# A change to a kernel

A Trainium2 kernel in raw Bass. Each change is traced through the code before it is run; then its result is given, and at the end why.

## The inputs

From the reference program:

~~~python
kernel_name = 'mk_xattn_ffn_d2_seqx_r4_e4d80d'
~~~

The reference program's inputs, by name, type and shape:

~~~text
x: float32 [2, 1024, 256]
ctx_768: float32 [2, 77, 192]
mask_BxS2_bk0: bool [2, 77]
L0_xattn_Wq: float32 [256, 256]
L0_xattn_bq: float32 [256]
L0_xattn_Wk: float32 [192, 256]
L0_xattn_bk: float32 [256]
L0_xattn_Wv: float32 [192, 256]
L0_xattn_bv: float32 [256]
L0_xattn_Wo: float32 [256, 256]
L0_xattn_bo: float32 [256]
L0_ffn_W1: float32 [1024, 256]
L0_ffn_b1: float32 [1024]
L0_ffn_W2: float32 [256, 1024]
L0_ffn_b2: float32 [256]
L1_xattn_ln_x_g: float32 [192]
L1_xattn_ln_x_b: float32 [192]
L1_xattn_ln_l_g: float32 [256]
L1_xattn_ln_l_b: float32 [256]
L1_xattn_qn_g: float32 [64]
L1_xattn_kn_g: float32 [64]
L1_xattn_Wq: float32 [256, 256]
L1_xattn_Wkv: float32 [512, 192]
L1_xattn_Wlkv: float32 [512, 256]
L1_xattn_Wo: float32 [256, 256]
L1_xattn_bo: float32 [256]
L1_ffn_gate_w: float32 [8, 256]
L1_ffn_gate_b: float32 [8]
L1_ffn_w1: float32 [8, 256, 1024]
L1_ffn_b1: float32 [8, 1024]
L1_ffn_w3: float32 [8, 256, 1024]
L1_ffn_b3: float32 [8, 1024]
L1_ffn_w2: float32 [8, 512, 256]
L1_ffn_b2: float32 [8, 256]
L1_ffn_sw1: float32 [256, 1024]
L1_ffn_sb1: float32 [1024]
L1_ffn_sw3: float32 [256, 1024]
L1_ffn_sb3: float32 [1024]
L1_ffn_sw2: float32 [512, 256]
L1_ffn_sb2: float32 [256]
~~~

## The kernel

This version passes the check below. Parts that the changes do not touch are left out, as marked.

~~~python
import concourse.bass as bass
from concourse import mybir
from contextlib import ExitStack
import numpy as np
_INS = ['x', 'ctx_768', 'mask_BxS2_bk0', 'L0_xattn_Wq', 'L0_xattn_bq', 'L0_xattn_Wk', 'L0_xattn_bk', 'L0_xattn_Wv',
        'L0_xattn_bv', 'L0_xattn_Wo', 'L0_xattn_bo', 'L0_ffn_W1', 'L0_ffn_b1', 'L0_ffn_W2', 'L0_ffn_b2',
        'L1_xattn_ln_x_g', 'L1_xattn_ln_x_b', 'L1_xattn_ln_l_g', 'L1_xattn_ln_l_b', 'L1_xattn_qn_g', 'L1_xattn_kn_g',
        'L1_xattn_Wq', 'L1_xattn_Wkv', 'L1_xattn_Wlkv', 'L1_xattn_Wo', 'L1_xattn_bo', 'L1_ffn_gate_w', 'L1_ffn_gate_b',
        'L1_ffn_w1', 'L1_ffn_b1', 'L1_ffn_w3', 'L1_ffn_b3', 'L1_ffn_w2', 'L1_ffn_b2', 'L1_ffn_sw1', 'L1_ffn_sb1',
        'L1_ffn_sw3', 'L1_ffn_sb3', 'L1_ffn_sw2', 'L1_ffn_sb2']
class Chain:
    def __init__(self, eng, sem):
        self.eng, self.sem, self.base, self.n, self.at, self.per = eng, sem, 0, 0, None, 0
    def loop(self, at, per):
        self.at, self.per, self.n = at, per, 0
# ... lines 16 to 27 left out
def program(nc, ins, out):
    f32, bf16, i32, f32r = mybir.dt.float32, mybir.dt.bfloat16, mybir.dt.int32, mybir.dt.float32r
    ALU, ACT, AX = mybir.AluOpType, mybir.ActivationFunctionType, mybir.AxisListType
    P = 128
    B, S, D = ins['x'].shape
    SK, DC = ins['ctx_768'].shape[1:]
    T = B * S // P
    TB = S // P
    KC = D // P
    SKB = B * SK
    HID = ins['L0_ffn_W1'].shape[0]
    HC = HID // P
    DH = ins['L1_xattn_qn_g'].shape[0]
    NH = D // DH
# ... lines 42 to 44 left out
    I = I2 // 2
# ... lines 46 to 51 left out
    LN_EPS, RMS_EPS, QB, QEPS = 1e-5, 1e-8, 127.0, 1e-5
    MAGIC = 12582912.0
# ... lines 54 to 60 left out
    NB = 2 * I2 + D
    ctx = ExitStack()
    with ctx:
        ctx.enter_context(nc.allow_non_contiguous_dma(reason="short bias columns"))
        def sb(name, shape, dt=f32):
            return ctx.enter_context(nc.sbuf_tensor(name, shape, dt))
        def sem(name):
            return ctx.enter_context(nc.semaphore(name))
# ... lines 69 to 75 left out
        early.enter_context(nc.sbuf_tensor("early_rest", [P, SHARED_AT * WEXP - SPLIT], f32))
        split = lambda name: [early.enter_context(nc.sbuf_tensor(f"{name}{u}", [P, KW], f32r)) for u in range(B)]
        q_hi = split("q_hi")
        q_lo = split("q_lo")
        k_hl = split("k_hl")
# ... lines 81 to 83 left out
        aux = sb("aux", [P, 5376])
# ... lines 85 to 105 left out
        h_f = [scr.take(HID) for _ in range(2)]
        h_q = [scr.take(HID, dt=bf16) for _ in range(2)]
# ... lines 108 to 115 left out
        first = scr.at
# ... lines 117 to 144 left out
        xn = ax.take(4 * D, 4)
        xnT = ax.take(KC * 512, KC)
        xq = [ax.take(D, dt=bf16) for _ in range(2)]
# ... lines 148 to 164 left out
        bias_f = aux[:, 0:NB]
# ... lines 166 to 168 left out
        ones_b = sb("ones_b", [P, P], bf16)
        before = sb("before", [P, P], bf16)
        bias_b = sb("bias_b", [96, NB], bf16)
# ... lines 172 to 175 left out
        root_a, root_s, root_t, rstd = (sm.take(T * 2 * NH + 2 * NH) for _ in range(4))
# ... lines 177 to 183 left out
        qg, kg = cols[:, 14:15], cols[:, 15:16]
        wsum, wsc, winv = cols[:, 16:18], cols[:, 18:20], cols[:, 20:22]
        amax, aden, arow = cols[:, 22:24], cols[:, 24:26], cols[:, 26:28]
        hmax, hden, hrow = cols[:, 28:30], cols[:, 30:32], cols[:, 32:34]
        yden = cols[:, 34:36]
        maskc_u = sb("maskc_u", [SK, B], i32)
        mask_row = sb("mask_row", [1, SKB], bf16)
        mask_col = sb("mask_col", [SK, B])
        mx4, sums4 = sm.take(4), sm.take(4)
        mx8 = sm.take(TB)
        negm = sm.take(TB)
        p0T = xnT[:, 0, :]
        banks = ctx.enter_context(nc.psum_tensor("banks", [P, 8 * 512], f32))
        pb = [banks[:, n * 512:(n + 1) * 512] for n in range(8)]
# ... lines 198 to 213 left out
        hot = sb("hot", [96, SLOTS], bf16)
        eno_i = sb("eno_i", [P, 1], i32)
        eno, eno_sh = sb("eno", [P, 1]), sb("eno_sh", [P, 1])
        names = """ld_x ld_l0 ld_ffn ld_l1 ld_route ld_shared ld_e0 ld_mid ld_late ld_last const prep_full prep_free ctx_n w_abs
# ... lines 218 to 224 stand in the diff
            zero xdram scat
            """.split()
        s = {n: sem(n) for n in names}
        st_in = [sem(f"ym_in{u}") for u in range(2)]
# ... lines 229 to 235 left out
        NLD = {}
# ... lines 237 to 241 left out
        def _(sp):
            def load(dst, src, to):
                sp.dma_start(dst, src).then_inc(s[to], 16)
                NLD[to] = NLD.get(to, 0) + 16
            load(l0_wq[:], W['L0_xattn_Wq'].rearrange("(c p) n -> p c n", p=P), 'ld_l0')
            load(ctx_sb[0:SK], W['ctx_768'].rearrange("b k c -> k b c"), 'ld_l0')
            for dst, w in ((l0_wk, 'L0_xattn_Wk'), (l0_wv, 'L0_xattn_Wv')):
                load(dst[:, 0, :], W[w][0:P, :], 'ld_l0')
                load(dst[0:DCR, 1, :], W[w][P:DC, :], 'ld_l0')
            load(l0_wo[:], W['L0_xattn_Wo'].rearrange("(c p) n -> p c n", p=P), 'ld_l0')
            for dst, w in ((bk0, 'L0_xattn_bk'), (bv0, 'L0_xattn_bv'), (bq0, 'L0_xattn_bq')):
                load(dst, W[w].rearrange("(c p) -> p c", p=P), 'ld_l0')
# ... lines 254 to 259 left out
            for dst, w in ((lg, 'L1_xattn_ln_l_g'), (lb, 'L1_xattn_ln_l_b')):
                load(dst, W[w].rearrange("(c p) -> p c", p=P), 'ld_l1')
            for dst, w in ((xg, 'L1_xattn_ln_x_g'), (xb, 'L1_xattn_ln_x_b')):
                load(dst[:, 0:1], W[w][0:P].rearrange("(p a) -> p a", a=1), 'ld_l1')
                load(dst[0:DCR, 1:2], W[w][P:DC].rearrange("(p a) -> p a", a=1), 'ld_l1')
            for dst, w in ((qg, 'L1_xattn_qn_g'), (kg, 'L1_xattn_kn_g')):
                for r in range(0, P, DH):
                    load(dst[r:r + DH], W[w].rearrange("(p a) -> p a", a=1), 'ld_l1')
# ... lines 268 to 305 left out
            sp.wait_ge(s['r_bias'], 1)
            def tiles(k, n, src, dst):
                def turn(t, u, first):
                    if not first:
                        sp.wait_ge(m[k]['xinT_full'], t - 1)
                    sp.dma_start(x_in[u], src[bass.ds(t * P, P), :]).then_inc(m_x[k][u], 16)
                def store(t, u):
# ... lines 313 to 315 left out
                    sp.dma_start(dst[bass.ds(t * P, P), :], y_sb[u]).then_inc(m_st[k][u], 16)
                turn(0, 0, True)
                turn(1, 1, True)
                with sp.Fori(0, (n - 2) // 2) as i:
# ... lines 320 to 340 left out
        def _(pool):
# ... lines 342 to 345 left out
            g.memset(ones_b[:], 1.0)
# ... lines 347 to 350 left out
            link(g.affine_select(out=before[:], in_=ones_b[:], compare_op=ALU.is_gt, fill=0.0, base=0,
                                 pattern=[[1, P]], channel_multiplier=-1))
            link(g.memset(mv[:], 1.0))
            link(g.memset(ctxT[:], 0.0))
            link(g.memset(woT[:], 0.0))
# ... lines 356 to 366 stand in the diff
                                x_sb[:, bass.ds(t, 1), :].rearrange("p a d -> p (a d)"),
                                bo1_all[:], ALU.add).then_inc(s['l_bo'], 1)
            pool.wait_ge(s['l_bo'], T)
            pool.wait_ge(s['l_free'], 1)
            g.memset(bias_f, 0.0).then_inc(s['r_zero'], 1)
            for u in range(2):
                link(g.memset(k_hl[u][:, S + SK:KW].bitcast(f32), 0.0))
                link(g.memset(k_hi[u][DH:DA, 0:S + SK].bitcast(f32), 1.0))
                link(g.memset(vh[u][:, :, DH:DA], 1.0))
            def head(n, h, b):
                if n is not None:
                    pool.wait_ge(s['a_o'], n - 1)
                pool.wait_ge(s['a_hi'], 5 if n is None and b == 0 else 10 if n is None else n * 5 + 5)
                col = h * DH + 2 * D
                g.tensor_copy(vh[b][:, 0:TB, 0:DH], qkv[:, b * TB:(b + 1) * TB, bass.ds(col, DH)])
                g.tensor_copy(vh[b][0:SK, TB, 0:DH], ckv[0:SK, b, bass.ds(h * DH + D, DH)]).then_inc(s['a_v'], 1)
# ... lines 383 to 399 stand in the diff
                                 pattern=[[1, E], [-1, E]], channel_multiplier=0))
            g.iota(slot_no[:], pattern=[[1, SLOTS]], base=0, channel_multiplier=0,
                   allow_small_or_imprecise_dtypes=True).then_inc(s['r_table'], 1)
            pool.wait_ge(s['zero'], 16 * SLOTS)
            for t in range(T):
                pool.wait_ge(s['r_x'], t + 1)
                g.tensor_copy(xm[:, t, :], xn[:, t % 4, :]).then_inc(s['r_xm'], 1)
            def folded(dst, src):
                n = E // 2
                while n > 1:
                    link(g.tensor_tensor(src[:, :, 0:n], src[:, :, 0:n], src[:, :, n:2 * n], ALU.add))
                    n //= 2
                link(g.tensor_tensor(dst.unsqueeze(2), src[:, :, 0:1], src[:, :, 1:2], ALU.add))
            pool.wait_ge(s['r_start'], 1)
            link(g.tensor_tensor(row[:], pos[:, 0:T, :], tstart.unsqueeze(1).to_broadcast([P, T, E]), ALU.add))
# ... lines 415 to 424 left out
            def routed(e):
                at = e * WEXP
                for off, w, c in ((OFF1, W['L1_ffn_w1'], KC), (OFF3, W['L1_ffn_w3'], KC), (OFF2, W['L1_ffn_w2'], IC)):
                    n = w.shape[-1]
# ... lines 429 to 435 left out
            def pick(dst, t, sem):
                g.tensor_copy(dst[0:96, :], hot[:, bass.ds(t, 1)].to_broadcast([96, P])).then_inc(m[1][sem], 1)
# ... lines 438 to 463 left out
        def _(pe):
            mm = nc.tensor.matmul
# ... lines 466 to 475 left out
            pe.wait_ge(s['ld_l0'], NLD['ld_l0'])
# ... lines 477 to 509 left out
            def turn_w1(kc):
                pe.wait_ge(s['f_pre'], 1)
# ... lines 512 to 515 left out
            def turn_w2(half):
                pe.wait_ge(s['f_pre'], 2)
# ... lines 518 to 523 left out
            def turn_wq():
                pe.wait_ge(s['ld_l1'], NLD['ld_l1'])
# ... lines 526 to 566 left out
            def weights_sums():
                pe.wait_ge(s['w_abs'], 1)
                mm(pb[2][:, 510:512], ones[:], wsum, start=True, stop=True).then_inc(s['w_sum'], 1)
# ... lines 570 to 610 left out
            def ffn_in(t, u, first):
                pe.wait_ge(s['f_xq'], t + 1)
# ... lines 613 to 615 left out
                last.then_inc(s['f_xqT_full'], 1)
                pe.wait_ge(s['f_xqT'], t + 1)
                if not first:
                    pe.wait_ge(s['f_acc'], t - 1)
# ... lines 620 to 623 left out
                last.then_inc(s['f_h'], 1)
            def ffn_out(t, u):
                pe.wait_ge(s['f_hq'], t + 1)
# ... lines 627 to 629 left out
                last.then_inc(s['f_hqT_full'], 1)
                pe.wait_ge(s['f_hqT'], t + 1)
                pe.wait_ge(s['f_yout'], t)
                for hc in range(HC):
                    last = mm(pb[6][:, 0:D], h_qT[u][:, hc, :], w2T[:, hc, :], start=hc == 0, stop=hc == HC - 1)
                last.then_inc(s['f_y'], 1)
# ... lines 636 to 638 left out
            with pe.Fori(0, (T - 2) // 2) as i:
# ... lines 640 to 643 left out
            def proj_in(t, u):
                pe.wait_ge(s['l_xh'], t + 1)
                pe.wait_ge(s['l_xT'], t)
                for kc in range(KC):
                    last = tr(pb[0][:, kc * P:(kc + 1) * P], xn[:, u, kc * P:(kc + 1) * P], ident[:])
                last.then_inc(s['l_xT_full'], 1)
            def proj(t, u, first):
                pe.wait_ge(s['l_xT'], t + 1)
                if not first:
                    pe.wait_ge(s['l_qk'], t - 1)
                    pe.wait_ge(s['l_v'], t - 1)
                for o, a, n in ((pb[1 + 2 * u], 0, 2 * D), (pb[2 + 2 * u], 2 * D, D)):
                    for kc in range(KC):
                        last = mm(o[:, 0:n], xnT[:, kc, u * P:(u + 1) * P], wT[:, kc, a:a + n], start=kc == 0, stop=kc == KC - 1)
# ... lines 658 to 663 left out
            with pe.Fori(0, (T - 4) // 2) as i:
# ... lines 665 to 670 left out
            TP = pb[7]
            KTILES = [(c * P, P) for c in range(TB)] + [(S, SK)]
            NU = 2 * len(KTILES)
            flat = lambda v: v.rearrange("p a b -> p (a b)")
# ... lines 675 to 684 stand in the diff
                        last = tr(TP[:, j * P:(j + 1) * P], src[:, (k % 2) * 4 + j, :], ident[:])
# ... lines 686 to 699 stand in the diff
                    pe.wait_ge(s['a_negm'], n + 1)
                claim(use + half)
                for j in range(4):
                    last = mm(TP[DH:DA, j * P:(j + 1) * P], negm[:, half * 4 + j:half * 4 + j + 1], ident[:], start=True, stop=True)
                last.then_inc(s['t_full'], 1)
            def scores(n, b, q):
                c, half = divmod(q, 2)
                a, w = KTILES[c]
                if q >= 2 or not isinstance(n, int) or n > 0:
                    pe.wait_ge(s['a_p'], n * NU + (q - 1))
                cols = slice(half * 512, (half + 1) * 512)
                mm(pb[3 + q % 2][0:w, :], k_hl[b][:, a:a + w], q_hi[b][:, cols], start=True, stop=False)
                mm(pb[3 + q % 2][0:w, :], k_hi[b][0:DA, a:a + w], q_lo[b][0:DA, cols], start=False, stop=True)\
                    .then_inc(s['a_s_full'], 1)
            def values(n, b, q):
# ... lines 715 to 717 left out
                mm(pb[5 + half][0:DA, :], vh[b][0:w, c, :], pT[q % 3][0:w, :], start=c == 0,
                   stop=c == len(KTILES) - 1).then_inc(s['a_pv'], 1)
            def joined(n, h, use, b, t):
                if t == 0:
                    pe.wait_ge(s['a_o'], n + 1)
                claim(use + t)
                mm(TP[:, 0:D + 1], oT[b][0:DA, t * P:(t + 1) * P], flat(woT[0:DA, bass.ds(h, 1), :]), start=True, stop=True)\
                    .then_inc(s['t_full'], 1)
            def step(n, b, h_last, use, first, last):
                pe.wait_ge(s['t_free'], use)
                pe.wait_ge(s['a_khi'], n + 1)
                pe.wait_ge(s['a_v'], n + 1)
                out_at = use if last else use + 5
                minus_at = use + 5 if first else use + 5 + TB
                scores(n, b, 0)
                for q in range(NU):
                    if q + 1 < NU:
                        scores(n, b, q + 1)
                    if q == 0 and not first:
                        pe.wait_ge(s['a_o'], n)
                    values(n, b, q)
                    if q < 5 and not last:
                        turned(n + 1, use, 1 - b, q)
                    if 5 <= q < 5 + TB:
                        if not last:
                            maxima(n + 1, use, 1 - b, q - 5)
                        if not first:
                            joined(n - 1, h_last, out_at, 1 - b, q - 5)
                    if q in (15, 16) and not last:
                        minus(n + 1, minus_at, q - 15)
# ... lines 748 to 757 stand in the diff
            with pe.Fori(0, NH - 1) as i:
                step(i * 2 + 1, 1, i, i * (2 * USES) + (USES - 1), False, False)
                step(i * 2 + 2, 0, i, i * (2 * USES) + (2 * USES - 1), False, False)
            end = (HEADS - 1) * USES - 1
            step(HEADS - 1, 1, NH - 1, end, False, True)
            for t in range(TB):
                joined(HEADS - 1, NH - 1, end + TB, 1, t)
            GATES, PLACES = slice(0, T * E), T * E
            with pe.Fori(0, T // 4) as i:
                for u in range(4):
                    t = i * 4 + u
                    pe.wait_ge(s['r_x'], t + 1)
                    for kc in range(KC):
                        last = tr(pb[u][:, kc * P:(kc + 1) * P], xn[:, u, kc * P:(kc + 1) * P], ident[:])
                    last.then_inc(s['r_xT_full'], 1)
                for u in range(4):
                    t = i * 4 + u
                    pe.wait_ge(s['r_xT'], t + 1)
                    for kc in range(KC):
                        last = mm(pb[7][:, bass.ds(t * E, E)], xnT[:, kc, u * P:(u + 1) * P], gateT[:, kc, :],
                                  start=kc == 0, stop=kc == KC - 1)
                    last.then_inc(s['r_logit'], 1)
            def places():
                pe.wait_ge(s['r_sel'], 1)
                o = pb[7][:, PLACES:PLACES + (T + 1) * E]
                mm(o[:, 0:T * E], before[:], flat(sel_b), start=True, stop=False)
                mm(o[:, T * E:], ones_b[:], sel_b[:, 0, :], start=False, stop=False)
                for t in range(T):
                    n = T - max(t, 1)
                    later = o[:, (t + 1) * E:(t + 1 + n) * E].rearrange("p (a b) -> p a b", a=n)
                    last = mm(later, ones_b[:], sel_b[:, t:t + 1, :].to_broadcast([P, n, E]), start=False, stop=t == T - 1)
                last.then_inc(s['r_pos_full'], 1)
            def mixture(k, n, where, hot_of, split, between):
# ... lines 791 to 809 left out
                def second(t, u, at):
# ... lines 811 to 816 left out
                    mm(pb[6][:, 0:D], hot_of(u)[1], bias_b[:, 2 * I2:NB], start=False, stop=True).then_inc(m[k]['y'], 1)
                def step(t, u, turn, at_before, at, more):
                    first = at_before is None
# ... lines 820 to 848 left out
            pe.wait_ge(s['ld_shared'], NLD['ld_shared'])
            pe.wait_ge(s['r_bias'], 1)
            pe.wait_ge(s['r_hot_sh'], 1)
            mixture(0, T, lambda t: SHARED_AT * WEXP, lambda u: (hot_sh[:], hot_sh[:]), PLACES_AT, places)
            pe.wait_ge(s['ld_e0'], NLD['ld_e0'])
            pe.wait_ge(s['ld_mid'], NLD['ld_mid'])
# ... lines 855 to 859 left out
            mixture(1, SLOTS, slot_at, lambda u: (hot_t[u][0:96, :], hot_y[u][0:96, :]), (OTHERS - 1) // 2,
                    lambda: pe.wait_ge(s['ld_last'], NLD['ld_last']))
        @block.scalar
        def _(act):
# ... lines 864 to 908 left out
            def tokens0(it):
                act.wait_ge(s['g_xnT_full'], it + 1)
                a(xnT[:, 0, :], pb[0][:], ACT.Copy)
                a(xnT[:, 1, :], pb[1][:], ACT.Copy).then_inc(s['g_xnT'], 1)
            tokens0(0)
            for it in range(T // 4):
# ... lines 915 to 917 left out
                a(flat(p0), flat(p0), ACT.Exp, scale=SCALE0).then_inc(s['g_p'], 1)
# ... lines 919 to 921 left out
            def ffn_T(t, u):
                act.wait_ge(s['f_xqT_full'], t + 1)
                a(xqT[u][:].rearrange("p a b -> p (a b)"), pb[7][:].bitcast(bf16)[:, 0:D], ACT.Copy).then_inc(s['f_xqT'], 1)
            def ffn_act(t, u):
                act.wait_ge(s['f_acc'], t + 1)
                a(h_f[u], h_f[u], ACT.Gelu).then_inc(s['f_amax'], 1)
            def ffn_quant(t, u):
                act.wait_ge(s['f_hqT_full'], t + 1)
                a(h_qT[u][:].rearrange("p a b -> p (a b)"), pb[4 + u][:].bitcast(bf16), ACT.Copy).then_inc(s['f_hqT'], 1)
            ffn_T(0, 0)
            with act.Fori(0, (T - 2) // 2) as i:
# ... lines 933 to 943 left out
            def proj_T(t, u, first):
                act.wait_ge(s['l_xT_full'], t + 1)
                if not first:
                    act.wait_ge(s['l_qkv'], t - 1)
                for kc in range(KC):
                    last = a(xnT[:, kc, u * P:(u + 1) * P], pb[0][:, kc * P:(kc + 1) * P], ACT.Identity,
                             scale=lg[:, kc:kc + 1], bias=lb[:, kc:kc + 1])
                last.then_inc(s['l_xT'], 1)
            def proj_qk(t, u):
                act.wait_ge(s['l_qkv'], t + 1)
                act.wait_ge(s['const'], 2)
                a(qkv[:, bass.ds(t, 1), 0:2 * D].rearrange("p a d -> p (a d)"), pb[1 + 2 * u][:], ACT.Copy)\
# ... lines 956 to 958 left out
            with act.Fori(0, (T - 2) // 2) as i:
                for u in range(2):
                    proj_qk(i * 2 + u, u)
                    proj_T(i * 2 + (2 + u), u, False)
            proj_qk(T - 2, 0)
            proj_qk(T - 1, 1)
# ... lines 965 to 976 stand in the diff
            def step(n, b, use, first, last):
                minus_at = use + 5 if first else use + 5 + TB
                for q in range(NU):
                    act.wait_ge(s['a_s_full'], n * NU + (q + 1))
                    if q >= 3 or not first:
                        act.wait_ge(s['a_pv'], n * NU + (q - 2))
                    if q < 2 * TB:
# ... lines 984 to 986 left out
                    if 1 <= q <= 5 and not last:
                        high(n + 1, use, 1 - b, q - 1)
                    if q in (16, 17) and not last:
                        minus(minus_at, 1 - b, q - 16)
                act.wait_ge(s['a_pv'], n * NU + NU)
# ... lines 992 to 998 stand in the diff
            with act.Fori(0, NH - 1) as i:
                step(i * 2 + 1, 1, i * (2 * USES) + (USES - 1), False, False)
                step(i * 2 + 2, 0, i * (2 * USES) + (2 * USES - 1), False, False)
            step(HEADS - 1, 1, (HEADS - 1) * USES - 1, False, True)
            root(T)
            with act.Fori(0, T // 4) as i:
                for u in range(4):
# ... lines 1006 to 1008 left out
                    a(xnT[:, :, u * P:(u + 1) * P], pb[u][:, 0:D].rearrange("p (a b) -> p a b", a=KC), ACT.Copy).then_inc(s['r_xT'], 1)
            act.wait_ge(s['r_e'], 1)
            a(score[:], score[:], ACT.Exp).then_inc(s['r_exp'], 1)
            def mixture(k, n):
                def tokens(t, u):
                    act.wait_ge(m[k]['xinT_full'], t + 1)
                    a(x_inT[u][:].rearrange("p a b -> p (a b)"), pb[4][:, 0:D], ACT.Copy).then_inc(m[k]['xinT'], 1)
                def lifted(t, side):
                    act.wait_ge(m[k]['prod'], t * 2 + (1 + side))
                    act.wait_ge(m[k]['lined' if side else 'gated'], t)
                    a(lift[side], pb[2 * side + 1][:], ACT.Copy).then_inc(m[k]['lifted'], 1)
                def hidden(t):
                    act.wait_ge(m[k]['hT_full'], t + 1)
                    a(h_moeT[:].rearrange("p a b -> p (a b)"), pb[5][:], ACT.Copy).then_inc(m[k]['hT'], 1)
                def result(t, u, turn):
                    act.wait_ge(m_st[k][u], turn * 16)
                    act.wait_ge(m[k]['y'], t + 1)
                    a(y_sb[u], pb[6][:, 0:D], ACT.Copy).then_inc(m[k]['ysb'], 1)
                def step(t, u, turn, first, more):
                    lifted(t, 0)
                    if not first:
                        hidden(t - 1)
                    act.wait_ge(m[k]['gated'], t + 1)
                    a(sig, gate, ACT.Sigmoid, scale=ALPHA).then_inc(m[k]['sigd'], 1)
                    lifted(t, 1)
                    if more:
                        tokens(t + 1, 1 - u)
                    if not first and k == 1:
                        result(t - 1, 1 - u, turn)
                tokens(0, 0)
# ... lines 1039 to 1051 left out
        def _(ve):
# ... lines 1053 to 1070 left out
            ve.wait_ge(s['ld_x'], NLD['ld_x'])
# ... lines 1072 to 1079 left out
            ve.wait_ge(s['ld_l0'], NLD['ld_l0'])
# ... lines 1081 to 1083 left out
            v.tensor_scalar(root_a[:, 0:T + B], mv[:, :, 1], LN_EPS, None, ALU.add).then_inc(s['root_in'], 1)
# ... lines 1085 to 1102 left out
            def magnitudes():
# ... lines 1104 to 1107 left out
                ve.wait_ge(s['ld_ffn'], NLD['ld_ffn'])
                v.tensor_reduce(wsum[:, 0:1], w1_raw[:], AX.XY, ALU.add, apply_absolute_value=True)
                v.tensor_reduce(wsum[:, 1:2], w2_raw[:], AX.XY, ALU.add, apply_absolute_value=True).then_inc(s['w_abs'], 1)
            def ternary(k):
# ... lines 1112 to 1116 left out
                link(v.tensor_scalar(raw[:], raw[:], winv[:, k:k + 1], MAGIC, ALU.mult, ALU.add))
                link(v.tensor_scalar(raw[:], raw[:], MAGIC, 1.0, ALU.subtract, ALU.min))
                v.tensor_scalar(q, raw[:], -1.0, None, ALU.max).then_inc(s['f_pre'], 1)
            def masks():
                ve.wait_ge(s['ld_l1'], NLD['ld_l1'])
                v.tensor_scalar(mask_row[:], mask_u[0:1, :], BIG, -BIG, ALU.mult, ALU.add)
                link(v.tensor_scalar(mask_col[:], maskc_u[:], BIG, -BIG, ALU.mult, ALU.add))
# ... lines 1124 to 1126 left out
            for it in range(T // 4):
                ve.wait_ge(s['g_sc'], it + 1)
                sc = pb[2][:, 0:4 * SK].rearrange("p (a b) -> p a b", a=4)
                link(v.tensor_reduce(mx4, sc, AX.X, ALU.max))
                v.tensor_tensor(p0[:], sc, mx4.unsqueeze(2).to_broadcast([P, 4, SK]), ALU.subtract).then_inc(s['g_sh'], 1)
# ... lines 1132 to 1134 left out
                link(v.tensor_reduce(sums4, p0[:], AX.X, ALU.add))
# ... lines 1136 to 1140 left out
                for u in range(4):
                    t = it * 4 + u
                    last = v.scalar_tensor_tensor(x_sb[:, t, :], pb[4 + u // 2][:, (u % 2) * D:(u % 2 + 1) * D],
                                                  sums4[:, u:u + 1], x_sb[:, t, :], ALU.mult, ALU.add)
                link(last)
                for u in range(4):
                    t = it * 4 + u
                    last = v.bn_stats(stats[:, t, :], x_sb[:, t, :])
                link(last)
# ... lines 1150 to 1166 stand in the diff
                last.then_inc(s['f_acc'], 1)
            def ffn_requantise(t, u):
                ve.wait_ge(s['f_amax'], t + 1)
                link(v.tensor_reduce(hmax[:, u:u + 1], h_f[u], AX.X, ALU.max, apply_absolute_value=True))
# ... lines 1171 to 1179 stand in the diff
                v.scalar_tensor_tensor(tile(t), pb[6][:, 0:D], hden[:, u:u + 1], tile(t), ALU.mult, ALU.add)\
# ... lines 1181 to 1199 stand in the diff
            aggregate()
            link(v.tensor_scalar(root_a[:, 0:T], mv[:, 0:T, 1], LN_EPS, None, ALU.add))
            v.tensor_copy(root_t[:, 0:1], root_a[:, 0:1]).then_inc(s['root_in'], 1)
            norm(T, 0.0)
# ... lines 1204 to 1207 left out
            v.tensor_scalar(root_a[:, 0:T], root_t[:, 0:T], LN_EPS, None, ALU.add).then_inc(s['root_in'], 1)
# ... lines 1209 to 1211 left out
            def proj_tokens(t, u):
                normalise(xn[:, u, :], t).then_inc(s['l_xh'], 1)
            def proj_kept(t, u):
# ... lines 1215 to 1219 left out
                v.tensor_reduce(ss_l[:, bass.ds(t * (2 * NH), 2 * NH)], sq[u].rearrange("p (a b) -> p a b", a=2 * NH), AX.X, ALU.add)
            ss_l = p0[:].rearrange("p a b -> p (a b)")
            NSS = T * 2 * NH + 2 * NH
            link(v.memset(ss_l[:, 0:NSS], 1.0))
            ve.wait_ge(s['prep_free'], NLD['prep'])
            for b in range(B):
                link(v.tensor_tensor(sq[b][0:SK, 0:D], ckv[0:SK, b, 0:D], ckv[0:SK, b, 0:D], ALU.mult))
                v.tensor_reduce(ss_l[0:SK, T * 2 * NH + b * NH:T * 2 * NH + (b + 1) * NH],
                                sq[b][0:SK, 0:D].rearrange("p (a b) -> p a b", a=NH), AX.X, ALU.add)
            proj_tokens(0, 0)
            proj_tokens(1, 1)
            with ve.Fori(0, (T - 2) // 2) as i:
                link.loop(i, 2)
# ... lines 1233 to 1241 left out
            v.tensor_scalar(root_a[:, 0:NSS], ss_l[:, 0:NSS], 1.0 / DH, None, ALU.mult).then_inc(s['root_in'], 1)
            norm(NSS, RMS_EPS)
            rq = rstd[:, 0:T * 2 * NH].rearrange("p (a b) -> p a b", a=T)
            link(v.tensor_scalar(rq[:, :, 0:NH], rq[:, :, 0:NH], float(DH) ** -0.5, None, ALU.mult))
            HEADS, USES = B * NH, 5 + TB + 2
            ve.wait_ge(s['l_bo'], T)
            def scaled(h, b):
                for dst, a0, r0 in ((q_dup, 0, 0), (k_dup[:, 0:TB, :], D, NH)):
                    src = qkv[:, b * TB:(b + 1) * TB, bass.ds(h * DH + a0, DH)].unsqueeze(2).to_broadcast([P, TB, 2, DH])
                    r = rq[:, b * TB:(b + 1) * TB, bass.ds(h + r0, 1)].unsqueeze(2).to_broadcast([P, TB, 2, DH])
                    v.tensor_tensor(dst.rearrange("p t (a d) -> p t a d", a=2), src, r, ALU.mult)
                rc = rstd[0:SK, bass.ds(h + (b * NH + T * 2 * NH), 1)]
# ... lines 1254 to 1271 stand in the diff
            def joined(use, b, t):
                ve.wait_ge(s['t_full'], use + (t + 1))
                link(v.reciprocal(yden[:, 0:1], pb[7][:, D:D + 1]))
                x_t = x_sb[:, b * TB + t, :]
                v.scalar_tensor_tensor(x_t, pb[7][:, 0:D], yden[:, 0:1], x_t, ALU.mult, ALU.add).then_inc(s['t_free'], 1)
            def step(n, b, use, h_next, first, last, more):
                if not last:
                    for k in range(5):
                        low(n + 1, 1 - b, k)
                for t in range(TB):
                    if not last:
                        maximum(n + 1, t)
                    if not first:
                        joined(use if last else use + 5, 1 - b, t)
                if not last:
                    minus(n + 1)
                if more:
# ... lines 1289 to 1300 stand in the diff
                step(i * 2 + 1, 1, i * (2 * USES) + (USES - 1), i + 1, False, False, True)
                step(i * 2 + 2, 0, i * (2 * USES) + (2 * USES - 1), i + 2, False, False, True)
            link.done(NH - 2)
            end = (HEADS - 3) * USES - 1
            step(HEADS - 3, 1, end, NH - 1, False, False, True)
# ... lines 1306 to 1308 left out
            for t in range(TB):
                joined(end + TB, 1, t)
            ve.wait_ge(s['t_free'], end + 2 * TB)
            v.tensor_copy(mx4[:, 0:1], yden[:, 0:1]).then_inc(s['a_oT'], 1)
            ve.wait_ge(s['a_oT'], 1)
            with ve.Fori(0, T) as t:
                link.loop(t, 1)
                link(statistics(t))
            link.done(T)
            aggregate()
            v.tensor_scalar(root_a[:, 0:T], mv[:, 0:T, 1], LN_EPS, None, ALU.add).then_inc(s['root_in'], 1)
            norm(T, 0.0)
            with ve.Fori(0, T // 4) as i:
                for u in range(4):
                    ve.wait_ge(s['r_xm'], i * 4)
                    ve.wait_ge(s['r_xT_full'], i * 4)
                    normalise(xn[:, u, :], i * 4 + u).then_inc(s['r_x'], 1)
            wide = lambda ap: ap.unsqueeze(2).to_broadcast([P, T, E])
            ve.wait_ge(s['r_logit'], T)
            lg3 = pb[7][:, 0:T * E].rearrange("p (a b) -> p a b", a=T)
            link(v.tensor_reduce(den16, lg3, AX.X, ALU.max))
            v.tensor_tensor(score[:], lg3, wide(den16), ALU.subtract).then_inc(s['r_e'], 1)
            ve.wait_ge(s['r_exp'], 1)
            link(v.tensor_reduce(den16, score[:], AX.X, ALU.add))
            link(v.reciprocal(den16, den16))
            link(v.tensor_tensor(score[:], score[:], wide(den16), ALU.mult))
            link(v.tensor_tensor(biased[:], score[:], gateb[:].unsqueeze(1).to_broadcast([P, T, E]), ALU.add))
# ... lines 1336 to 1343 left out
            link(v.tensor_tensor(bg1, bg1, bg2, ALU.add))
            link(v.tensor_reduce(rank[:], bg1, AX.X, ALU.add))
# ... lines 1346 to 1348 left out
            def places():
                ve.wait_ge(s['r_pos_full'], 1)
                link(v.tensor_copy(flat(pos[:]), pb[7][:, T * E:(2 * T + 1) * E]))
                link(v.tensor_scalar(ntile, pos[:, T, :], 1.0 / P, 0.5 - 0.5 / P, ALU.mult, ALU.add))
                link(v.tensor_scalar(ntile_r, ntile, MAGIC, None, ALU.add))
                link(v.tensor_scalar(ntile, ntile_r, MAGIC, None, ALU.subtract))
                link(v.tensor_tensor_scan(tend, ones[:, 0:E], ntile, 0.0, ALU.mult, ALU.add))
                link(v.tensor_tensor(tstart, tend, ntile, ALU.subtract))
# ... lines 1357 to 1360 left out
                link(v.tensor_reduce(slot_e[:], slot_cmp[:], AX.X, ALU.add))
# ... lines 1362 to 1364 left out
            def mixture(k, n, split, between):
                def step(t):
# ... lines 1367 to 1376 left out
                    v.scalar_tensor_tensor(h_moe, line, 1.0, sig, ALU.add, ALU.mult).then_inc(m[k]['hid'], 1)
                def result(t):
                    ve.wait_ge(m[k]['y'], t + 1)
                    v.tensor_tensor(tile(t), tile(t), pb[6][:, 0:D], ALU.add).then_inc(m[k]['ysb'], 1)
# ... lines 1381 to 1415 left out
~~~

## The check

Each version is built for the chip and then run in the instruction-level simulator with its race detector on. The run must end, and the outputs must be finite and agree with the reference within bounds. A version can fail by a data race, a semaphore race, a deadlock, NaN or inf, wrong values, a read of memory that it has not written, or a refusal by the build. The simulator fills memory that was never written with NaN and refuses most reads of bytes that still belong to an earlier tile.

## Change 1, to the kernel above

~~~diff
--- before.py
+++ after.py
@@ -218,7 +218,7 @@
             w_sum
             root_in root_out chain chain_pool
             g_xn g_xnT_full g_xnT g_sc g_sh g_p g_pT_full g_pT g_av
-            f_xq f_xqT_full f_xqT f_acc f_pre f_h f_amax f_h127 f_hq f_hqT_full f_hqT f_y f_yout f_b2
+            f_xm f_hm f_xq f_xqT_full f_xqT f_acc f_pre f_h f_amax f_h127 f_hq f_hqT_full f_hqT f_y f_yout f_b2
             l_free l_xh l_xT_full l_xT l_qkv l_qk l_v l_sq l_ss l_bo
             a_qk a_v a_hi a_khi t_full t_free a_mx_full a_mx_free a_negm a_s_full a_p a_pv a_o a_oT
             r_x r_xm r_xT_full r_xT r_logit r_e r_exp r_sel r_pos_full r_pos r_slot r_zero r_bias r_hot_sh r_table r_start
@@ -356,11 +356,27 @@
             link(g.memset(woT[DH:DA, :, D:D + 1], 1.0))
             g.iota(eno_i[:], pattern=[[0, 1]], base=0, channel_multiplier=1).then_inc(s['const'], 1)
             flat = lambda v: v.rearrange("p a b -> p (a b)")
-            with pool.Fori(0, T) as t:
-                pool.wait_ge(s['f_xq'], t + 1)
+            def tokens(t, u, first):
+                pool.wait_ge(s['f_xm'], t + 1)
+                if not first:
+                    pool.wait_ge(s['f_xqT_full'], t - 1)
+                g.tensor_scalar(xq[u][:], xn[:, u, :], MAGIC, QB, ALU.subtract, ALU.min).then_inc(s['f_xq'], 1)
                 g.tensor_tensor(x_sb[:, bass.ds(t, 1), :].rearrange("p a d -> p (a d)"),
                                 x_sb[:, bass.ds(t, 1), :].rearrange("p a d -> p (a d)"),
                                 b2_all[:], ALU.add).then_inc(s['f_b2'], 1)
+            def hidden(t, u, first):
+                pool.wait_ge(s['f_hm'], t + 1)
+                if not first:
+                    pool.wait_ge(s['f_hqT_full'], t - 1)
+                g.tensor_scalar(h_q[u], h_f[u], MAGIC, QB, ALU.subtract, ALU.min).then_inc(s['f_hq'], 1)
+            tokens(0, 0, True)
+            tokens(1, 1, True)
+            hidden(0, 0, True)
+            with pool.Fori(0, (T - 2) // 2) as i:
+                for u in range(2):
+                    tokens(i * 2 + (2 + u), u, False)
+                    hidden(i * 2 + (1 + u), 1 - u, False)
+            hidden(T - 1, 1, False)
             with pool.Fori(0, T) as t:
                 pool.wait_ge(s['l_xh'], t + 1)
                 g.tensor_tensor(x_sb[:, bass.ds(t, 1), :].rearrange("p a d -> p (a d)"),
@@ -383,17 +399,19 @@
                 g.tensor_copy(k_hi[b][0:DH, 0:S + SK], k_hl[b][0:DH, 0:S + SK]).then_inc(s['a_khi'], 1)
             head(None, 0, 0)
             head(None, 0, 1)
-            pool.wait_ge(s['ld_route'], NLD['ld_route'])
+            PARTS = 3
             part = bias_part[0:96, :]
-            for k in range(3):
-                link(g.tensor_copy(part, bias_f[0:96, :]))
-                link(g.tensor_copy(bias_b[32 * k:32 * k + 32, :], part[32 * k:32 * k + 32, :]))
-                if k < 2:
-                    link(g.tensor_tensor(bias_f[0:96, :], bias_f[0:96, :], part, ALU.subtract))
-            pool.sem_inc(s['r_bias'], 1)
-            with pool.Fori(0, NH - 1) as i:
+            for i in range(NH - 1):
                 for b in range(B):
                     head(i * 2 + (2 + b), i + 1, b)
+                for k in range(PARTS)[i::NH - 1]:
+                    if k == 0:
+                        pool.wait_ge(s['ld_route'], NLD['ld_route'])
+                    link(g.tensor_copy(part, bias_f[0:96, :]))
+                    link(g.tensor_copy(bias_b[32 * k:32 * k + 32, :], part[32 * k:32 * k + 32, :]))
+                    if k < PARTS - 1:
+                        link(g.tensor_tensor(bias_f[0:96, :], bias_f[0:96, :], part, ALU.subtract))
+            pool.sem_inc(s['r_bias'], 1)
             pool.wait_ge(s['a_oT'], 1)
             link(g.memset(lower[:], 1.0))
             link(g.affine_select(out=lower[:], in_=lower[:], compare_op=ALU.is_gt, fill=0.0, base=0,
@@ -675,10 +693,11 @@
             def claim(use):
                 if not isinstance(use, int) or use > 0:
                     pe.wait_ge(s['t_free'], use)
-            def turned(n, use, b, k):
+            def turned(n, use, b, k, TP=TP):
                 if k == 0:
                     pe.wait_ge(s['a_qk'], n + 1)
-                claim(use + k)
+                if TP is pb[7]:
+                    claim(use + k)
                 if k < 4:
                     src = q_dup if k < 2 else k_dup
                     for j in range(4):
@@ -686,14 +705,14 @@
                 else:
                     last = tr(TP[:, 0:SK], k_dup[0:SK, TB, :], ident[0:SK, 0:SK])
                 last.then_inc(s['t_full'], 1)
-            def maxima(n, use, b, t):
+            def maxima(n, use, b, t, o=0, ahead=0):
                 if t == 0:
                     pe.wait_ge(s['t_free'], use + 5)
-                if t > 0 or not isinstance(n, int) or n > 0:
-                    pe.wait_ge(s['a_mx_free'], n * TB + t)
+                if t > ahead or not isinstance(n, int) or n > 0:
+                    pe.wait_ge(s['a_mx_free'], n * TB + (t - ahead))
                 for a, w in ((0, 512), (512, 512), (S, SK + SK % 2)):
-                    mm(banks[:, a:a + w], q_hi[b][:, t * P:(t + 1) * P], k_hl[b][:, a:a + w], start=True, stop=a < S)
-                mm(banks[:, S:S + SK], ones_b[0:1, :], mask_row[0:1, b * SK:(b + 1) * SK], start=False, stop=True)\
+                    mm(banks[:, o + a:o + a + w], q_hi[b][:, t * P:(t + 1) * P], k_hl[b][:, a:a + w], start=True, stop=a < S)
+                mm(banks[:, o + S:o + S + SK], ones_b[0:1, :], mask_row[0:1, b * SK:(b + 1) * SK], start=False, stop=True)\
                     .then_inc(s['a_mx_full'], 1)
             def minus(n, use, half):
                 if half == 0:
@@ -748,10 +767,10 @@
             HEADS = B * NH
             USES = 5 + TB + 2
             for k in range(5):
-                turned(0, 0, 0, k)
+                turned(0, 0, 0, k, pb[3 + k])
             pe.wait_ge(s['a_v'], 1)
             for t in range(TB):
-                maxima(0, 0, 0, t)
+                maxima(0, 0, 0, t, t % 2 * 3 * 512, 1)
             for half in range(2):
                 minus(0, 5, half)
             step(0, 0, 0, 7, True, False)
@@ -965,12 +984,12 @@
             root(T * 2 * NH + 2 * NH)
             NU = 2 * (TB + 1)
             HEADS, USES = B * NH, 5 + TB + 2
-            def high(n, use, b, k):
+            def high(n, use, b, k, o=pb[7]):
                 act.wait_ge(s['t_full'], use + (k + 1))
                 act.wait_ge(s['const'], 2)
                 dst, gam = ((q_hi[b][:, (k % 2) * 512:(k % 2 + 1) * 512], qg) if k < 2 else
                             (k_hl[b][:, (k - 2) * 512:min((k - 1) * 512, S + SK)], kg))
-                a(dst, pb[7][:, 0:dst.shape[-1]], ACT.Copy, scale=gam[:, :]).then_inc(s['a_hi'], 1)
+                a(dst, o[:, 0:dst.shape[-1]], ACT.Copy, scale=gam[:, :]).then_inc(s['a_hi'], 1)
             def minus(use, b, half):
                 act.wait_ge(s['t_full'], use + (half + 1))
                 a(q_lo[b][DH:DA, half * 512:(half + 1) * 512], pb[7][DH:DA, :], ACT.Copy).then_inc(s['t_free'], 1)
@@ -992,7 +1011,7 @@
                 a(oT[b][0:DA, 0:512], pb[5][0:DA, :], ACT.Copy)
                 a(oT[b][0:DA, 512:S], pb[6][0:DA, :], ACT.Copy).then_inc(s['a_o'], 1)
             for k in range(5):
-                high(0, 0, 0, k)
+                high(0, 0, 0, k, pb[3 + k])
             for half in range(2):
                 minus(5, 0, half)
             step(0, 0, 7, True, False)
@@ -1150,17 +1169,20 @@
             aggregate()
             v.tensor_scalar(root_a[:, 0:T], mv[:, 0:T, 1], LN_EPS, None, ALU.add).then_inc(s['root_in'], 1)
             norm(T, 0.0)
-            def ffn_quantise(t, u):
+            def ffn_quantise(t, u, first):
+                if not first:
+                    ve.wait_ge(s['f_xq'], t - 1)
                 link(normalise(xn[:, u, :], t))
                 link(v.tensor_reduce(amax[:, u:u + 1], xn[:, u, :], AX.X, ALU.max, apply_absolute_value=True))
                 link(v.tensor_scalar(aden[:, u:u + 1], amax[:, u:u + 1], QEPS, None, ALU.max))
                 link(v.reciprocal(arow[:, u:u + 1], aden[:, u:u + 1]))
                 link(v.tensor_scalar(arow[:, u:u + 1], arow[:, u:u + 1], QB, None, ALU.mult))
-                link(v.tensor_scalar(xn[:, u, :], xn[:, u, :], arow[:, u:u + 1], MAGIC, ALU.mult, ALU.add))
                 v.tensor_scalar(aden[:, u:u + 1], aden[:, u:u + 1], wsc[:, 0:1], 1.0 / QB, ALU.mult, ALU.mult)
-                v.tensor_scalar(xq[u][:], xn[:, u, :], MAGIC, QB, ALU.subtract, ALU.min).then_inc(s['f_xq'], 1)
-            def ffn_hidden(t, u):
+                v.tensor_scalar(xn[:, u, :], xn[:, u, :], arow[:, u:u + 1], MAGIC, ALU.mult, ALU.add).then_inc(s['f_xm'], 1)
+            def ffn_hidden(t, u, first):
                 ve.wait_ge(s['f_h'], t + 1)
+                if not first:
+                    ve.wait_ge(s['f_hq'], t - 1)
                 for half in range(2):
                     c = slice(half * 512, (half + 1) * 512)
                     last = v.scalar_tensor_tensor(h_f[u][:, c], pb[2 * u + half][:], aden[:, u:u + 1], b1_all[:, c], ALU.mult, ALU.add)
@@ -1171,9 +1193,8 @@
                 link(v.tensor_scalar(hden[:, u:u + 1], hmax[:, u:u + 1], QEPS, None, ALU.max))
                 link(v.reciprocal(hrow[:, u:u + 1], hden[:, u:u + 1]))
                 link(v.tensor_scalar(hrow[:, u:u + 1], hrow[:, u:u + 1], QB, None, ALU.mult))
-                link(v.tensor_scalar(h_f[u], h_f[u], hrow[:, u:u + 1], MAGIC, ALU.mult, ALU.add))
                 v.tensor_scalar(hden[:, u:u + 1], hden[:, u:u + 1], wsc[:, 1:2], 1.0 / QB, ALU.mult, ALU.mult)
-                v.tensor_scalar(h_q[u], h_f[u], MAGIC, QB, ALU.subtract, ALU.min).then_inc(s['f_hq'], 1)
+                v.tensor_scalar(h_f[u], h_f[u], hrow[:, u:u + 1], MAGIC, ALU.mult, ALU.add).then_inc(s['f_hm'], 1)
             def ffn_finish(t, u):
                 ve.wait_ge(s['f_y'], t + 1)
                 ve.wait_ge(s['f_b2'], t + 1)
@@ -1181,19 +1202,19 @@
                     .then_inc(s['f_yout'], 1)
                 ve.wait_ge(s['f_yout'], t + 1)
                 link(statistics(t))
-            ffn_quantise(0, 0)
-            ffn_quantise(1, 1)
-            ffn_hidden(0, 0)
+            ffn_quantise(0, 0, True)
+            ffn_quantise(1, 1, True)
+            ffn_hidden(0, 0, True)
             ffn_requantise(0, 0)
             with ve.Fori(0, (T - 2) // 2) as i:
-                link.loop(i, 24)
+                link.loop(i, 20)
                 for u in range(2):
-                    ffn_quantise(i * 2 + (2 + u), u)
-                    ffn_hidden(i * 2 + (1 + u), 1 - u)
+                    ffn_quantise(i * 2 + (2 + u), u, False)
+                    ffn_hidden(i * 2 + (1 + u), 1 - u, False)
                     ffn_finish(i * 2 + u, u)
                     ffn_requantise(i * 2 + (1 + u), 1 - u)
             link.done((T - 2) // 2)
-            ffn_hidden(T - 1, 1)
+            ffn_hidden(T - 1, 1, False)
             ffn_finish(T - 2, 0)
             ffn_requantise(T - 1, 1)
             ffn_finish(T - 1, 1)
@@ -1254,18 +1275,18 @@
                 csrc = ckv[0:SK, b, bass.ds(h * DH, DH)].unsqueeze(1).to_broadcast([SK, 2, DH])
                 v.tensor_scalar(k_dup[0:SK, TB, :].rearrange("p (a d) -> p a d", a=2), csrc, rc, None, ALU.mult)\
                     .then_inc(s['a_qk'], 1)
-            def low(n, b, k):
+            def low(n, b, k, o=pb[7]):
                 ve.wait_ge(s['a_hi'], n * 5 + (k + 1))
                 if k < 2:
-                    hi, dst, src, gam = q_hi[b][0:DH], q_lo[b][0:DH], pb[7][0:DH], qg[0:DH, :]
+                    hi, dst, src, gam = q_hi[b][0:DH], q_lo[b][0:DH], o[0:DH], qg[0:DH, :]
                 else:
-                    hi, dst, src, gam = k_hl[b][DH:P], k_hl[b][DH:P], pb[7][DH:P], kg[DH:P, :]
+                    hi, dst, src, gam = k_hl[b][DH:P], k_hl[b][DH:P], o[DH:P], kg[DH:P, :]
                 at = slice((k % 2) * 512, (k % 2 + 1) * 512) if k < 4 else slice(S, S + SK)
                 v.scalar_tensor_tensor(dst[:, at], src[:, 0:at.stop - at.start], gam, hi[:, at].bitcast(f32), ALU.mult, ALU.subtract)\
                     .then_inc(s['t_free'], 1)
-            def maximum(n, t):
+            def maximum(n, t, o=0):
                 ve.wait_ge(s['a_mx_full'], n * TB + (t + 1))
-                v.tensor_reduce(mx8[:, t:t + 1], banks[:, 0:S + SK], AX.X, ALU.max).then_inc(s['a_mx_free'], 1)
+                v.tensor_reduce(mx8[:, t:t + 1], banks[:, o:o + S + SK], AX.X, ALU.max).then_inc(s['a_mx_free'], 1)
             def minus(n):
                 ve.wait_ge(s['a_mx_free'], n * TB + TB)
                 v.tensor_scalar(negm, mx8, -1.0, None, ALU.mult).then_inc(s['a_negm'], 1)
@@ -1289,12 +1310,11 @@
                     scaled(h_next, b)
             scaled(0, 0)
             for k in range(5):
-                low(0, 0, k)
-            ve.wait_ge(s['t_free'], 5)
+                low(0, 0, k, pb[3 + k])
+            for t in range(TB):
+                maximum(0, t, t % 2 * 3 * 512)
+            minus(0)
             scaled(0, 1)
-            for t in range(TB):
-                maximum(0, t)
-            minus(0)
             step(0, 0, 7, 1, True, False, True)
             with ve.Fori(0, NH - 2) as i:
                 link.loop(i, 2 * TB)
~~~

### Trace

1. Hunks in order.
 - The names list gains `f_xm` and `f_hm`.
 - Pool: one loop becomes `tokens`/`hidden`. It writes `xq`, `h_q` and `x_sb`, reads `xn` and `h_f`, and increments `f_xq`, `f_hq` and `f_b2`.
 - Pool: the bias split (`bias_f`, `bias_part`, `bias_b`) moves into a Python-unrolled head loop. `r_bias` comes after that loop.
 - PE: `turned` takes a bank, and `maxima` takes `o` and `ahead`. The prologue uses pb[3..7], then banks 0-2 and 3-5.
 - Scalar: `high` takes a bank.
 - - Vector: `ffn_quantise` and `ffn_requantise` lose their last op. `link.loop` goes from 24 to 20.
 - Vector: `low` and `maximum` take a bank or offset. The wait on `t_free` 5 goes, and `scaled(0, 1)` moves down.

2. Sizes. `proj` writes `2 * D` columns into one bank and quarters reuse `D`-wide halves, so D=256 and KC=2. The two-copy layout of `k_hl` gives DH=64, so NH=4. With `q_lo` in two 512 halves, S=1024 and TB=8. B=2 follows from the two-step head loops, so T=16. USES=15.

3. Is `xn[:, u, :]` overwritten while Pool reads it? Vector for t=2 waits `f_xq >= 1`, which is Pool's tokens(0). For t=3 it waits 2, and for t=15 it waits 14, which is tokens(13). Each is the previous user of that half. Is `xq[u]` overwritten under PE? Pool for t=2 waits `f_xqT_full >= 1`, and for t=15 waits 14. Both buffers are closed.

4. The `x_sb` add of `b2_all` formerly followed `f_xq`. It now follows `f_xm >= t + 1`, whose producer comes after the linked `normalise(xn[:, u, :], t)`, so the read of tile t is finished. `ffn_finish` still waits `f_b2 >= t + 1`.

5. `h_f[u]`: Vector hidden(t) waits `f_hq >= t - 1`. For t=1 the value is 0, harmless because half 1 has no earlier Pool reader. For t=2 it is 1, and for t=15 it is 14. Pool's `h_q[u]` waits `f_hqT_full >= t - 1`. `f_hm` comes from the last write of `h_f`, after GELU through `f_amax`.

6. Could the Pool order deadlock? Pool runs tokens 0, 1, hidden 0, then (2, h1), (3, h2), ..., (15, h14), then h15. Vector runs q0 q1 h0 r0, then q2 h1 f0 r1, q3 h2 f1 r2. q2 needs tokens(0). h1 needs `f_h` 2, fed by tokens(1). f0 needs `f_y` 1, fed by Pool hidden(0), whose `f_hm` came from r0. Tokens(2) needs only q2 and PE's transpose of tile 0. After the last trip Vector r15 comes before f15, so Pool h15 feeds it. No cycle shows. Part of the PE order is left out, but its printed waits have the same names and values.

7. Chain count. Quantise has normalise, reduce, max, reciprocal and mult: 5 links. Requantise has 4 (reduce, max, reciprocal, mult). Finish has 1. That is 10 per tile, 20 per trip; previously 6 + 5 + 1 gave 24. The new constant agrees.

8. Scalars on Vector. The Trainium skill (VectorE, the DRAIN section) says DRAIN does not make a same-engine read-after-write safe. `arow` is linked before the `xn` op, with the `aden` op between. `aden` is next read in `ffn_hidden`, behind `f_h`, which follows `f_xm` → Pool → PE. `hden` is read behind `f_y`. No new adjacent dependence appears.

9. Pool legality. Both new ops are `tensor_scalar` from fp32 SBUF to bf16 SBUF. GpSimd cannot touch PSUM, and neither operand is there. Output partitions equal input partitions, so no Q7 core crosses another.

10. Attention prologue on PE. `turned(0, 0, 0, k, pb[3 + k])` writes banks 3 to 7. For k=0..3 there is no claim, and each bank is fresh. For k=4 the argument is the same list object as `TP`, so `claim(4)` waits `t_free >= 4`. Low 0..3 supply that from `t_full` 1..4, so no cycle. Earlier readers of banks 3 and 4 precede the root exchange and `scaled`, which raises `a_qk` for PE. The FFN readers of banks 5 to 7 are older still.

11. Could Scalar and Vector collide in a bank? `low(0,0,k)` waits `a_hi >= k + 1`, so high(k) has left bank 3+k while high(k+1) reads bank 4+k. PE writes a bank once before high reads it. No PSUM pair overlaps.

12. `maxima` with `ahead=1`. t=0 waits `t_free` 5 and writes banks 0-2. t=1 has no free wait and writes banks 3-5, columns 1536 to 2560+SK. All five lows, and through `a_hi` all highs, are done. t=2 waits `a_mx_free >= 1`, t=3 waits 2 and t=7 waits 6: each is the previous reader of its own half. Vector reads with the same `t % 2 * 3 * 512`. Each output starts on a bank boundary.

13. Does `scores(0,0,0)` overwrite bank 3 while maximum(0,7) reads banks 3-5? PE's `minus` first waits `a_negm >= 1`, and Vector issues that after `a_mx_free >= 8`. Closed. Head 1 maxima start at wait 8 with `o=0`.

14. `scaled(0, 1)` overwrites `q_dup` and `k_dup` without the old `t_free` wait. It follows low(4), whose `a_hi` 5 implies `t_full` 5, so all transposes have read them. PE's prologue needs `a_qk` 1 and `a_v` 1, not the moved op. Minus claims `t_free` 5 and 6, Scalar raises 6 and 7, and `step` waits 7.

15. Bias split. `range(3)[i::3]` gives k=0, 1, 2 for i=0, 1, 2, each once, in order and linked. `ld_route` is waited on at k=0. The head arguments 2..7 match the old loop. SP and PE see `r_bias` later, but heads wait on neither.

16. Does anything overwrite `bias_f` or `bias_part` before k=2 ends? k=2 runs after head 7's `a_khi`. Its only signal is `r_bias`, and Vector's routing `normalise(xn[:, u, :], ...)` waits on nothing from Pool in its first trip (`r_xm` 0). Formerly head 2's `a_v` came after the split and ordered it. `bias_f` is `aux[:, 0:NB]`, and `xn` comes from `ax.take`. If that range overlaps, this is an unordered pair. The start of `ax`, I2 and the place of `bias_part` are left out, so the printed lines establish no overlap. This stays open.

17. Weighing. The FFN handoff and the two-bank-set prologue close on printed waits. The riskiest printed access is maxima t=1 into banks 3-5, closed by `pe.wait_ge(s['t_free'], use + 5)`. The residual risk is a data race through aliasing of `aux` in step 16. The forecast is a pass, with that risk kept substantial.

Verdict before the run: it passes the check (chance of passing: 60 in 100).

### Result

The version failed with a data race.

~~~text
RaceCondition: Single-core race (core 0)
WRITE(aux) without proper synchronization with prior op READ(aux) which is Pool instruction #119, but this WRITE is only synchronized with Pool instructions through #118.
Prior Instruction I-458 :  PL TensorCopy out=[dt.bfloat16@wexp_set+51552:[[81920, 96], [1, 2304]]] in=[dt.float32@aux_set:[[5376, 96], [1, 2304]]]  update:S[chain_pool]++1
Current Instruction I-5650 : DVE TensorScalarPtr out=[dt.float32@aux_set:[[5376, 128], [1, 256]]] in=[dt.float32@x_sb_set:R[DVE_tmp_5655][[4096, 128], [1, 256]], dt.float32@small_set:R[DVE_tmp_5663][[800, 128], [1, 1]], dt.float32@small_set:R[DVE_tmp_5669][[800, 128], [1, 1]]] op0=AluOpType.subtract reverse0=False op1=AluOpType.mult reverse1=False apply_transpose=False is_tensor_scalar_addr=False is_scalar_tensor_tensor=False is_tensor_tensor_scan=False negate_second_output=False  update:S[r_x]++1
~~~

## Trying a fix

Step 16 found this: I-5650, the routing `normalise` raising `r_x`, writes `aux` while Pool #119, the k=2 copy of `bias_f`, may still read it; Vector is ordered through #118 only. Splitting each part before that trip's heads restores cover, also for `bias_part` in `wexp_set`.

~~~diff
--- before.py
+++ after.py
@@ -403,6 +403,4 @@
             part = bias_part[0:96, :]
             for i in range(NH - 1):
-                for b in range(B):
-                    head(i * 2 + (2 + b), i + 1, b)
                 for k in range(PARTS)[i::NH - 1]:
                     if k == 0:
@@ -412,4 +410,6 @@
                     if k < PARTS - 1:
                         link(g.tensor_tensor(bias_f[0:96, :], bias_f[0:96, :], part, ALU.subtract))
+                for b in range(B):
+                    head(i * 2 + (2 + b), i + 1, b)
             pool.sem_inc(s['r_bias'], 1)
             pool.wait_ge(s['a_oT'], 1)
~~~

The k=2 part now precedes heads 6 and 7, whose `a_v` and `a_khi` feed PE and, through the last attention results, Vector. Its routing write therefore follows every split read. `ld_route` is awaited before head 2, as in the passing kernel, so no new deadlock is expected. The link count and the three parts stay the same. The remaining risk is a later fault, likely among left-out users of `r_bias` or `wexp_set`. Chance of passing: 88 in 100.

The patched version passed the check.

The run confirms that all three parts placed before their trip's heads pass the check; the patched version was not run on a chip. The patch cures the fault. The split stays spread over three trips and `r_bias` keeps its place. What it gives up is heads 2 and 3 running before the `ld_route` wait, and each part running after its trip's heads. For this cure only the k=2 part had to move: the parts k=0 and k=1 already stood before heads 6 and 7. What the try says of `bias_part` in `wexp_set` rests on left-out lines, since the next writer of those bytes is not printed. No run tested the other hunks alone.

## Why change 1 failed

The deciding rule comes from the Trainium skill (overview): engines run independently, and unsynchronised access to the same memory is a real hazard. Before the change, the linked split stood in front of heads 2 to 7, so their increments carried its order through PE to Vector. A chip is exposed too: a late copy would put token values into `bias_b` rows 64 to 95. No run tested whether timing would ever allow this.

The trace in hindsight. Step 16 had the pair and the lost order. It then stopped at "the printed lines establish no overlap", and step 17 ranked `maxima` t=1 as riskiest and forecast a pass.

The assumption was that `xn` might lie clear of `aux[:, 0:NB]`. The printed Pool code argued otherwise. `pool.wait_ge(s['l_bo'], T)` and `pool.wait_ge(s['l_free'], 1)` stand directly before `g.memset(bias_f, 0.0)`, which suggests that `bias_f` takes over bytes of the projection phase, which uses `xn` and `xnT`. Vector's routing loop writes `xn` again, so `bias_f` must be dead by then. Asking what ended its life, and which signal told Vector so, would have made the missing edge the main finding. The patched version ends it before heads 6 and 7, whose signals reach Vector.

Step 7 holds on recount: 12 links per tile before and 10 after give 24 and 20.

To carry over. When reads of an aliased scratch view are moved later on one engine, find the next writer of those bytes on another engine and name the increment, on the last read or after it, that orders that write, directly or through a third engine. A guard on the view's first write is evidence that its bytes have other tenants.
